# A change to a kernel

A Trainium2 kernel in Tile for eight cores. Each change is traced through the code before it is run; then its result is given, and at the end why.

## The inputs

From the reference program:

~~~python
kernel_name = 'mk_hybrid_d1_jaxref_r8_65cbdb'
~~~

The reference program's inputs, by name, type and shape, before any split over the cores:

~~~text
L0_attn_a_x: bfloat16 [2, 1024, 128]
L0_attn_a_W_qk: bfloat16 [128, 2048]
L0_attn_a_W_out: bfloat16 [1024, 128]
L0_attn_b_W_in: bfloat16 [128, 512]
L0_attn_b_b_in: bfloat16 [512]
L0_attn_b_conv_w: bfloat16 [256, 3]
L0_attn_b_conv_b: bfloat16 [256]
L0_attn_b_W_dt: bfloat16 [256, 64]
L0_attn_b_b_dt: bfloat16 [64]
L0_attn_b_W_B: bfloat16 [256, 64]
L0_attn_b_b_B: bfloat16 [64]
L0_attn_b_W_C: bfloat16 [256, 64]
L0_attn_b_b_C: bfloat16 [64]
L0_attn_b_W_si: bfloat16 [64, 256]
L0_attn_b_b_si: bfloat16 [256]
L0_attn_b_D: bfloat16 [256]
L0_attn_b_W_out: bfloat16 [256, 128]
L0_attn_b_b_out: bfloat16 [128]
L0_ffn_gate_w: bfloat16 [128, 16]
L0_ffn_gate_b: bfloat16 [16]
L0_ffn_shared_wg: bfloat16 [128, 64]
L0_ffn_shared_wu: bfloat16 [128, 64]
L0_ffn_shared_wd: bfloat16 [64, 128]
L0_ffn_experts_wg: bfloat16 [16, 128, 64]
L0_ffn_experts_wu: bfloat16 [16, 128, 64]
L0_ffn_experts_wd: bfloat16 [16, 64, 128]
~~~

## The kernel

This version passes the check below.

~~~python
import contextlib
import concourse.bass as bass
from concourse import mybir
from concourse.expressions import smax
BF = mybir.dt.bfloat16
F32 = mybir.dt.float32
ACT = mybir.ActivationFunctionType
OP = mybir.AluOpType
PSUM = bass.MemoryType.PSUM
ENG = mybir.EngineType
ORDERED = {ENG.PE, ENG.Activation, ENG.DVE, ENG.Pool}
def input_shard_spec():
    return {"L0_attn_a_x": ("core_a", None, None)}
def rsqrt(nc, out, var, half):
    nc.vector.tensor_scalar(out=out, in0=var, scalar1=1e-5, scalar2=None, op0=OP.add)
    nc.gpsimd.tensor_tensor(out=out, in0=out, in1=half, op=OP.pow)
def layer_norm(nc, pool, x, out, half):
    st = pool.tile([128, 2, 6], F32, name="lnst")
    mv = pool.tile([128, 2, 2], F32, name="lnmv")
    rs = pool.tile([128, 2], F32, name="lnrs")
    for t in range(2):
        nc.vector.bn_stats(out=st[:, t, :], in_=x[:, t, :])
        nc.vector.bn_aggr(out=mv[:, t, :], in_=st[:, t, :])
        rsqrt(nc, rs[:, t:t + 1], mv[:, t, 1:2], half[:, 0:1])
    for t in range(2):
        nc.vector.tensor_scalar(out=out[:, t, :], in0=x[:, t, :], scalar1=mv[:, t, 0:1], scalar2=rs[:, t:t + 1], op0=OP.subtract, op1=OP.mult)
def warm_pe(nc, warm, bank, n):
    for k in range(n):
        nc.tensor.matmul(bank, lhsT=warm[:, 0:128], rhs=warm[:], start=True, stop=True)
def kernel(tc, ins, outs):
    nc = tc.nc
    x = ins["L0_attn_a_x"]
    out = outs[0]
    W = {k.replace("L0_attn_a_", "a_").replace("L0_attn_b_", "b_").replace("L0_ffn_", "f_"): (v[:, :, :] if len(v.shape) == 3 else v[:, :] if len(v.shape) == 2 else v[:]) for k, v in ins.items()}
    es = contextlib.ExitStack()
    with es:
        cp = es.enter_context(tc.tile_pool(name="const", bufs=1))
        wk = es.enter_context(tc.tile_pool(name="work", bufs=2))
        js = nc.sync.partition_id() % 4
        xk = cp.tile([128, 8, 128], BF, name="xk")
        xs = x[0].rearrange("(kb p) c -> p kb c", p=128)
        nc.sync.dma_start(out=xk[:, 0:4, :], in_=xs[:, 0:4, :])
        nc.scalar.dma_start(out=xk[:, 4:8, :], in_=xs[:, 4:8, :])
        wqk = cp.tile([128, 2048], BF, name="wqk")
        nc.scalar.dma_start(out=wqk[:, 1024:2048], in_=W["a_W_qk"][:, 1024:2048])
        nc.sync.dma_start(out=wqk[:, 0:1024], in_=W["a_W_qk"][:, 0:1024])
        xo = cp.tile([128, 2, 128], BF, name="xo")
        xv = x[0].rearrange("(i m) c -> i m c", m=128)[:, bass.ds(js * 32, 32), :].rearrange("i (r t) c -> i r (t c)", t=2)
        nc.sync.dma_start(out=xo[:].rearrange("p t c -> p (t c)"), in_=xv)
        def load(name, shape, src):
            t = cp.tile(shape, BF, name=name)
            nc.sync.dma_start(out=t[:], in_=src)
            return t
        wo = load("wo", [128, 8, 128], W["a_W_out"].rearrange("(g r) o -> r g o", r=128))
        win = load("win", [128, 512], W["b_W_in"])
        cwb = cp.tile([128, 256, 3], BF, name="cwb")
        nc.sync.dma_start(out=cwb[:], in_=W["b_conv_w"].rearrange("i k -> (i k)").partition_broadcast(128).rearrange("p (i k) -> p i k", k=3))
        binr = load("binr", [1, 256], W["b_b_in"][0:256].rearrange("(o i) -> o i", o=1))
        convb, bing, binm, Dc, bsi = (load(n, [128, 2], s.rearrange("(h p) -> p h", p=128)) for n, s in (
            ("convb", W["b_conv_b"]), ("bing", W["b_b_in"][256:512]), ("binm", W["b_b_in"][0:256]), ("Dc", W["b_D"]), ("bsi", W["b_b_si"])))
        cw = load("cw", [128, 2, 3], W["b_conv_w"].rearrange("(h p) k -> p h k", p=128))
        bdt = load("bdt", [64, 1], W["b_b_dt"].rearrange("(p o) -> p o", o=1))
        bBr, bCr = (load(n, [1, 64], W["b_b_" + n[1]].rearrange("(o i) -> o i", o=1)) for n in ("bBr", "bCr"))
        wdt, wB, wC = (load("w" + n, [128, 2, 64], W["b_W_" + n].rearrange("(h p) s -> p h s", p=128)) for n in ("dt", "B", "C"))
        wsi = load("wsi", [64, 256], W["b_W_si"])
        wob = load("wob", [128, 2, 128], W["b_W_out"].rearrange("(h p) o -> p h o", p=128))
        bob = load("bob", [128, 128], W["b_b_out"].partition_broadcast(128))
        gw = load("gw", [128, 16], W["f_gate_w"])
        gbias = load("gbias", [128, 16], W["f_gate_b"].partition_broadcast(128))
        swg = load("swg", [128, 64], W["f_shared_wg"])
        swu = load("swu", [128, 64], W["f_shared_wu"])
        swd = load("swd", [64, 128], W["f_shared_wd"])
        ewg = load("ewg", [128, 16, 64], W["f_experts_wg"].rearrange("e d i -> d e i"))
        ewu = load("ewu", [128, 16, 64], W["f_experts_wu"].rearrange("e d i -> d e i"))
        ewd = load("ewd", [128, 8, 128], W["f_experts_wd"].rearrange("(p e) i o -> (e i) p o", e=2))
        hal = cp.tile([128, 8, 16], BF, name="hal")
        allc = cp.tile([64, 8, 16], F32, name="allc")
        every = cp.tile([128, 8, 256], BF, name="every")
        with tc.manual_schedule(engines=ORDERED):
            pid = nc.vector.partition_id()
            jv = pid % 4
            bv = pid // 4
            warm = cp.tile([128, 512], BF, name="warm")
            nc.vector.memset(warm[:], 0.0)
            ident = cp.tile([128, 128], BF, name="ident")
            nc.gpsimd.memset(ident[:], 0.0)
            nc.gpsimd.affine_select(out=ident[:], in_=ident[:], compare_op=OP.not_equal, fill=1.0, base=0, pattern=[[-1, 128]], channel_multiplier=1)
            half = cp.tile([128, 4], F32, name="half")
            nc.gpsimd.memset(half[:], -0.5)
            xn = cp.tile([128, 8, 128], BF, name="xn")
            nc.gpsimd.memset(xn[:, :, 0:1], 1.0)
            cmat = cp.tile([128, 128], BF, name="cmat")
            nc.vector.tensor_copy(out=cmat[:], in_=ident[:])
            nc.vector.memset(cmat[0:1, :], -1.0)
            nc.vector.memset(cmat[0:1, 0:1], 0.0)
            mfull = cp.tile([128, 128], BF, name="mfull")
            nc.gpsimd.memset(mfull[:], 1.0)
            nc.gpsimd.affine_select(out=mfull[:], in_=mfull[:], compare_op=OP.is_ge, fill=0.0, base=0, pattern=[[1, 128]], channel_multiplier=-1)
            mask = cp.tile([128, 2, 2, 16], BF, name="mask")
            def make_mask():
                for k in range(2):
                    nc.vector.tensor_copy(out=mask[:, k, :, :], in_=mfull[:, bass.ds(jv * 32, 32)].rearrange("p (r t) -> p t r", t=2))
            def early_constants():
                nc.gpsimd.memset(sel[:], 0.0)
                sv = sel[:].rearrange("k p (f i) -> k (p f) i", f=2)
                nc.gpsimd.affine_select(out=sv, in_=sv, compare_op=OP.not_equal, fill=1.0, base=0, pattern=[[-1, 16], [0, 64]], channel_multiplier=1)
                nc.gpsimd.tensor_copy(out=identf[:], in_=ident[:])
                prep_steps[0]()
            identf = cp.tile([128, 128], F32, name="identf")
            gwf = cp.tile([128, 16], F32, name="gwf")
            sel = cp.tile([16, 8, 128], BF, name="sel")
            prep = dict(win=win, cwb=cwb, binr=binr, convb=convb, bing=bing, binm=binm, Dc=Dc, bsi=bsi, cw=cw, bdt=bdt, bBr=bBr, bCr=bCr,
                        wdt=wdt, wB=wB, wC=wC, wsi=wsi, wob=wob, bob=bob, ident=ident, half=half, warm=warm)
            x1 = cp.tile([128, 2, 128], F32, name="x1")
            prep_steps = ssm_prep(tc, cp, prep, jv, bv, gw, gwf)
            side = {14 + k: [f] for k, f in enumerate(prep_steps[1:])}
            attention(tc, cp, wk, xk, xn, wqk, wo, ident, cmat, mask, warm, xo, x1, jv, half, make_mask, early_constants, side, identf)
            ffnw = (gwf, gbias, swg, swu, swd, ewg, ewu, ewd, ident, identf, sel, half, warm)
            x2 = cp.tile([128, 2, 128], F32, name="x2")
            x3 = cp.tile([128, 2, 128], F32, name="x3")
            x4 = cp.tile([128, 2, 128], BF, name="x4")
            with tc.collective(replica_groups=[list(range(8))], shared_outs=[hal[:], allc[:], every[:]], sems=3) as cc:
                def gather(k, dst, src):
                    inc = cc.remote_dma_broadcast_einops(dst[:], src, remote_sem=cc.sems[k], repeat="R p f -> S p R f")
                    cc.wait_inc(cc.sems[k], inc, acquire=[dst[:]])
                ffn(tc, wk, x1, x2, ffnw, "f1")
                ssm(tc, wk, x2, x3, prep, lambda s: gather(0, hal, s), lambda s: gather(1, allc, s), hal, allc)
                ffn(tc, wk, x3, x4, ffnw, "f2")
                gather(2, every, x4[:].rearrange("p t c -> p (t c)"))
            ov = out.rearrange("b (i j r t) c -> b j i r (t c)", i=8, j=4, r=16)
            for r in range(8):
                (nc.gpsimd, nc.sync, nc.gpsimd, nc.scalar)[r % 4].dma_start(out=ov[r // 4][r % 4], in_=every[:, r, :])
def attention(tc, cp, wk, xk, xn, wqk, wo, ident, cmat, mask, warm, xo, x1, jv, half, make_mask, early_constants, side, identf):
    nc = tc.nc
    xnT = cp.tile([128, 1024], BF, name="xnT")
    wqT = cp.tile([128, 8, 128], BF, name="wqT")
    wkT = cp.tile([128, 8, 128], BF, name="wkT")
    A = cp.tile([128, 16, 128], BF, name="A")
    Bx = cp.tile([128, 16, 130], BF, name="Bx")
    qA = cp.tile([128, 8, 8, 2, 32], BF, name="qA")
    xq = cp.tile([128, 8, 2, 16], BF, name="xq")
    with tc.tile_pool(name="sp", bufs=4, space=PSUM) as sp, \
            tc.tile_pool(name="up", bufs=2, space=PSUM) as up, \
            tc.tile_pool(name="ptp", bufs=6) as ptp, \
            tc.tile_pool(name="usp", bufs=3) as usp, \
            tc.tile_pool(name="rcp", bufs=4) as rcp:
        def bank(dt=F32):
            return sp.tile([128, 512] if dt == F32 else [128, 1024], dt, name="S")
        copies = {"a": nc.scalar.copy, "v": nc.vector.tensor_copy}
        def wt(dst, off, half, eng):
            wp = bank()
            for k in range(4):
                c = off + (4 * half + k) * 128
                nc.tensor.matmul(wp[:, 128 * k:128 * k + 128], lhsT=wqk[:, c:c + 128], rhs=cmat[:], start=True, stop=True)
            copies[eng](out=dst[:, 4 * half:4 * half + 4, :], in_=wp[:].rearrange("p (a b) -> p a b", b=128))
        def prod(dst, lhs, rhs, g, eng):
            wp = bank()
            for k in range(4):
                h = 8 * (g // 2) + 2 * k + g % 2
                r = slice(64 * (h % 2), 64 * (h % 2) + 64)
                nc.tensor.matmul(wp[:, 128 * k:128 * k + 128], lhsT=lhs[r, h // 2, :], rhs=rhs[r, h // 2, :], start=True, stop=True)
            copies[eng](out=dst[:, 8 * (g // 2) + g % 2:8 * (g // 2) + 8:2, 0:128], in_=wp[:].rearrange("p (a b) -> p a b", b=128))
        def queries(p, eng):
            qp = bank()
            for k in range(2):
                nc.tensor.matmul(qp[:, 256 * k:256 * k + 256], lhsT=A[:, 2 * p + k, :], rhs=xq[:].rearrange("p i t r -> p (i t r)"), start=True, stop=True)
            copies[eng](out=qA[:, p, :, :, :].rearrange("p i h q -> p h i q"), in_=qp[:].rearrange("p (h i q) -> p h i q", h=2, i=8))
        def first_queries():
            for k, eng in ((0, "v"), (1, "a")):
                qp = bank()
                nc.tensor.matmul(qp[:, 0:256], lhsT=A[:, k, :], rhs=xq[:].rearrange("p i t r -> p (i t r)"), start=True, stop=True)
                copies[eng](out=qA[:, 0, :, k, :], in_=qp[:, 0:256].rearrange("p (i q) -> p i q", i=8))
        wps = up.tile([128, 512], F32, name="U")
        def dummies(n):
            for k in range(n):
                nc.tensor.matmul(wps[:], lhsT=warm[:, 0:128], rhs=warm[:], start=True, stop=True)
        dummies(9)
        st = wk.tile([128, 8, 6], F32, name="kst")
        mv = wk.tile([128, 8, 2], F32, name="kmv")
        rs = wk.tile([128, 8], F32, name="krs")
        for hf in range(2):
            g = slice(4 * hf, 4 * hf + 4)
            for k in range(4 * hf, 4 * hf + 4):
                nc.vector.bn_stats(out=st[:, k, :], in_=xk[:, k, :])
            for k in range(4 * hf, 4 * hf + 4):
                nc.vector.bn_aggr(out=mv[:, k, :], in_=st[:, k, :])
            rsqrt(nc, rs[:, g], mv[:, g, 1], half[:])
        def normalize(hf):
            for k in range(4 * hf, 4 * hf + 4):
                nc.vector.tensor_scalar(out=xn[:, k, 1:128], in0=xk[:, k, 1:128], scalar1=mv[:, k, 0:1], scalar2=rs[:, k:k + 1], op0=OP.subtract, op1=OP.mult)
        def trans(hf):
            tp = bank(BF)
            for k in range(4):
                nc.tensor.transpose(out=tp[:, 128 * k:128 * k + 128], in_=xn[:, 4 * hf + k, :], identity=ident[:])
            copies["av"[hf]](out=xnT[:, 512 * hf:512 * hf + 512], in_=tp[:, 0:512])
        wt(wkT, 1024, 0, "a")
        make_mask()
        wt(wqT, 0, 0, "a")
        normalize(0)
        early_constants()
        dummies(2)
        trans(0)
        normalize(1)
        prod(A, wqT, wkT, 0, "a")
        dummies(2)
        trans(1)
        prod(A, wqT, wkT, 1, "a")
        xqs = xnT[:].rearrange("p (i m) -> p i m", m=128)[:, :, bass.ds(jv * 32, 32)].rearrange("p i (r t) -> p i t r", t=2)
        nc.vector.tensor_copy(out=xq[:], in_=xqs)
        dummies(1)
        first_queries()
        nc.gpsimd.memset(Bx[:, :, 128:130], 0.0)
        nc.gpsimd.memset(Bx[0:1, :, 128:129], 1.0)
        blocks = [(p, kbs) for p in range(8) for kbs in ((0,), (7, 1), (6, 2), (5, 3), (4,))]
        S, P, U, UZ = {}, {}, {}, {}
        def score(b, ceil=None):
            p, kbs = blocks[b]
            S[b] = bank()
            o = 0
            for kb in kbs:
                n = 512 - 64 * kb
                nc.tensor.matmul(S[b][:, o:o + n], lhsT=xnT[:, 128 * kb:128 * kb + 128], rhs=qA[:, p, kb:8, :, :].rearrange("p i h q -> p (i h q)"), start=True, stop=True)
                o += n
            P[b] = ptp.tile([128, 512], BF, name="P")
            nc.scalar.activation(out=P[b][:, 0:o], in_=S[b][:, 0:o], func=ACT.Exp, scale=0.125)
            m64 = mask[:].rearrange("p k t r -> p (k t r)")
            if ceil is not None:
                o = 0
                for kb in kbs:
                    nc.vector.tensor_tensor(out=P[b][:, o:o + 64], in0=P[b][:, o:o + 64], in1=ceil[:], op=OP.min)
                    o += 512 - 64 * kb
            elif len(kbs) == 1:
                nc.gpsimd.tensor_tensor(out=P[b][:, 0:64], in0=P[b][:, 0:64], in1=m64, op=OP.mult)
            else:
                n = 512 - 64 * kbs[0]
                d = P[b][:, 0:2 * n].rearrange("p (a c) -> p a c", c=n)[:, :, 0:64]
                nc.gpsimd.tensor_tensor(out=d, in0=d, in1=m64.unsqueeze(1).to_broadcast([128, 2, 64]), op=OP.mult)
        def values(b):
            p, kbs = blocks[b]
            if kbs[0] == 0:
                U[p] = up.tile([128, 512], F32, name="U")
            o = 0
            for kb in kbs:
                n = 512 - 64 * kb
                nc.tensor.matmul(U[p][:, 64 * kb:512], lhsT=xn[:, kb, :], rhs=P[b][:, o:o + n], start=(kb == 0), stop=(kb == 4), skip_group_check=True)
                o += n
            if kbs[0] == 4:
                us = usp.tile([128, 4, 8, 16], BF, name="us")
                nc.vector.tensor_copy(out=us[:].rearrange("p a i r -> p i a r"), in_=U[p][:].rearrange("p (i a r) -> p i a r", i=8, a=4))
                UZ[p] = us
        def project(p, k):
            h = 2 * p + k
            zt = up.tile([128, 2, 129], F32, name="Z")
            for t in range(2):
                nc.tensor.matmul(zt[:, t, :], lhsT=UZ[p][:, 2 * k + t, :, :].rearrange("p i r -> p (i r)"), rhs=Bx[:, h, 0:129], start=True, stop=True)
            rc = rcp.tile([128, 2], F32, name="rc")
            nc.vector.reciprocal(out=rc[:], in_=zt[:, :, 128])
            for t in range(2):
                nc.vector.scalar_tensor_tensor(out=x1[:, t, :], in0=zt[:, t, 0:128], scalar=rc[:, t:t + 1], in1=(xo if h == 0 else x1)[:, t, :], op0=OP.mult, op1=OP.add)
        for b in range(3):
            score(b)
        extra = {0: [lambda: queries(1, "v")], 1: [lambda: prod(Bx, wkT, wo, 0, "v")], 2: [lambda: prod(Bx, wkT, wo, 1, "v")],
                 3: [lambda: wt(wkT, 1024, 1, "a")], 4: [lambda: wt(wqT, 0, 1, "v")], 5: [lambda: queries(2, "v")],
                 7: [lambda: prod(A, wqT, wkT, 2, "a")], 8: [lambda: queries(3, "v")], 9: [lambda: prod(A, wqT, wkT, 3, "a")],
                 11: [lambda: prod(Bx, wkT, wo, 2, "a")], 12: [lambda: prod(Bx, wkT, wo, 3, "v")]}
        for p in range(4, 8):
            extra.setdefault(5 * p - 7, []).append(lambda p=p: queries(p, "v"))
        for b, fs in side.items():
            extra.setdefault(b, []).extend(fs)
        flag = {}
        def norm_products(g):
            if g == 0:
                flag["G"] = bank()
            for h in range(8 * g, 8 * g + 8):
                nc.tensor.matmul(flag["G"][:, 0:128], lhsT=A[:, h, :], rhs=A[:, h, :], start=(h == 0), stop=(h == 15), skip_group_check=True)
        def norm_trace():
            sq = wk.tile([128, 128], F32, name="sq")
            flag["tr"] = wk.tile([128, 1], F32, name="tr")
            nc.vector.scalar_tensor_tensor(out=sq[:], in0=flag["G"][:, 0:128], scalar=1.0, in1=identf[:], op0=OP.mult, op1=OP.mult, accum_out=flag["tr"][:])
        def norm_flag():
            one = bank()
            nc.tensor.matmul(one[0:1, 0:1], lhsT=flag["tr"][:], rhs=onesf[:], start=True, stop=True)
            fi = wk.tile([1, 1], mybir.dt.int32, name="fi")
            nc.vector.tensor_scalar(out=fi[:], in0=one[0:1, 0:1], scalar1=16.0, scalar2=None, op0=OP.is_le)
            flag["fi"] = fi
        def norm_load():
            flag["v"] = nc.values_load(flag["fi"][:], engines=list(ORDERED), min_val=0, max_val=1)
        onesf = wk.tile([128, 1], F32, name="onesf")
        nc.gpsimd.memset(onesf[:], 1.0)
        extra.setdefault(29, []).append(lambda: norm_products(0))
        extra.setdefault(30, []).append(lambda: norm_products(1))
        extra.setdefault(30, []).append(norm_trace)
        extra.setdefault(31, []).append(norm_flag)
        extra.setdefault(34, []).append(norm_load)
        for b in range(len(blocks)):
            for f in extra.get(b, []):
                f()
            if b + 3 < len(blocks):
                score(b + 3)
            values(b)
            if b >= 7 and b % 5 in (2, 3):
                project(b // 5 - 1, b % 5 - 2)
        def next_table():
            nc.scalar.activation(out=warm[0:1, 1:2], in_=P[len(blocks) - 1][0:1, 0:1], func=ACT.Silu)
        next_table()
        for k in range(2):
            project(7, k)
        def subtract_maxima():
            kidx = cp.tile([128, 1024], F32, name="kidx")
            nc.gpsimd.iota(kidx[:], pattern=[[1, 1024]], base=0, channel_multiplier=0, allow_small_or_imprecise_dtypes=True)
            trow = cp.tile([1, 2, 8, 16], F32, name="trow")
            nc.vector.tensor_copy(out=trow[:].rearrange("p t i r -> p i t r"), in_=kidx[0:1, :].rearrange("p (i m) -> p i m", m=128)[:, :, bass.ds(jv * 32, 32)].rearrange("p i (r t) -> p i t r", t=2))
            later = cp.tile([128, 2, 1024], F32, name="later")
            for t in range(2):
                tk = bank()
                nc.tensor.matmul(tk[:, 0:1], lhsT=trow[:, t, :, :].rearrange("p i r -> p (i r)"), rhs=onesf[0:1, :], start=True, stop=True)
                tok = rcp.tile([128, 1], F32, name="tok")
                nc.vector.tensor_scalar(out=tok[:], in0=tk[:, 0:1], scalar1=0.5, scalar2=None, op0=OP.add)
                nc.vector.tensor_scalar(out=later[:, t, :], in0=kidx[:], scalar1=tok[:], scalar2=-1e30, op0=OP.is_gt, op1=OP.mult)
            for p in range(8):
                for k in range(2):
                    for t in range(2):
                        qs = qA[:, p, :, k, 16 * t:16 * t + 16]
                        qc = ptp.tile([128, 8, 16], BF, name="qc")
                        nc.vector.tensor_copy(out=qc[:], in_=qs)
                        ms = ptp.tile([128, 1024], F32, name="ms")
                        for hf in range(2):
                            sb = bank()
                            nc.tensor.matmul(sb[:], lhsT=qc[:].rearrange("p i r -> p (i r)"), rhs=xnT[:, 512 * hf:512 * hf + 512], start=True, stop=True)
                            nc.vector.tensor_tensor(out=ms[:, 512 * hf:512 * hf + 512], in0=sb[:], in1=later[:, t, 512 * hf:512 * hf + 512], op=OP.add)
                        m = rcp.tile([128, 1], F32, name="m")
                        nc.vector.reduce_max(out=m[:], in_=ms[:], axis=mybir.AxisListType.X)
                        mt = bank()
                        nc.tensor.matmul(mt[0:1, 0:128], lhsT=m[:], rhs=identf[:], start=True, stop=True)
                        nc.vector.tensor_scalar(out=qA[0:1, p, :, k, 16 * t:16 * t + 16], in0=mt[0:1, 0:128].rearrange("p (i r) -> p i r", r=16), scalar1=-1.0, scalar2=None, op0=OP.mult)
        with tc.If(flag["v"] < 1):
            subtract_maxima()
            ceil = cp.tile([128, 64], BF, name="ceil")
            nc.vector.tensor_scalar(out=ceil[:], in0=mask[:].rearrange("p k t r -> p (k t r)"), scalar1=3e38, scalar2=None, op0=OP.mult)
            for b in range(len(blocks)):
                score(b, ceil)
                values(b)
                if b % 5 == 4:
                    for k in range(2):
                        project(b // 5, k)
            next_table()
def ffn(tc, wk, xin, xout, weights, name):
    nc = tc.nc
    gwf, gbias, swg, swu, swd, ewg, ewu, ewd, ident, identf, sel, half, warm = weights
    with tc.tile_pool(name=name + "s", bufs=1) as fp, \
            tc.tile_pool(name=name + "w", bufs=4) as fw, \
            tc.tile_pool(name=name + "p", bufs=6, space=PSUM) as ps, \
            tc.tile_pool(name=name + "q", bufs=1, space=PSUM) as ps1:
        def bank():
            return ps.tile([128, 512], F32, name="k")
        yp = ps1.tile([128, 2, 128], F32, name="yp")
        ys = ps1.tile([128, 2, 128], F32, name="ys")
        warm_pe(nc, warm, bank()[:], 9)
        h = fp.tile([128, 2, 128], F32, name="h")
        layer_norm(nc, wk, xin, h, half)
        hT = fp.tile([128, 256], BF, name="hT")
        hTf = fp.tile([128, 256], F32, name="hTf")
        tps = [bank() for t in range(2)]
        for t in range(2):
            nc.tensor.transpose(out=tps[t][:, 0:128], in_=h[:, t, :], identity=identf[:])
        cs = [slice(0, 128), slice(128, 256)]
        nc.vector.tensor_copy(out=hTf[:, cs[0]], in_=tps[0][:, 0:128])
        nc.scalar.copy(out=hT[:, cs[1]], in_=tps[1][:, 0:128])
        nc.vector.tensor_copy(out=hTf[:, cs[1]], in_=tps[1][:, 0:128])
        nc.scalar.copy(out=hT[:, cs[0]], in_=tps[0][:, 0:128])
        rp = bank()
        for t in range(2):
            nc.tensor.matmul(rp[:, 16 * t:16 * t + 16], lhsT=hTf[:, cs[t]], rhs=gwf[:], start=True, stop=True)
        sh = bank()
        nc.tensor.matmul(sh[0:64, 0:256], lhsT=swg[:], rhs=hT[:], start=True, stop=True)
        nc.tensor.matmul(sh[0:64, 256:512], lhsT=swu[:], rhs=hT[:], start=True, stop=True)
        gu = {}
        def up(q):
            gu[q] = (bank(), bank())
            for w, dst in ((ewg, gu[q][0]), (ewu, gu[q][1])):
                for k in range(2):
                    p = 2 * q + k
                    nc.tensor.matmul(dst[:, 256 * k:256 * k + 256], lhsT=w[:, 2 * p:2 * p + 2, :].rearrange("p a b -> p (a b)"), rhs=hT[:], start=True, stop=True)
        sg, ag = {}, {}
        def silu(q):
            sg[q] = fw.tile([128, 512], BF, name="sg")
            nc.scalar.activation(out=sg[q][:], in_=gu[q][0][:], func=ACT.Silu)
        def times_u(q, eng):
            ag[q] = fw.tile([128, 512], BF, name="ag")
            eng.tensor_tensor(out=ag[q][:], in0=sg[q][:], in1=gu[q][1][:], op=OP.mult)
        up(0)
        up(1)
        z = fp.tile([128, 2, 16], F32, name="z")
        nc.vector.tensor_tensor(out=z[:], in0=rp[:, 0:32].rearrange("p (t e) -> p t e", t=2), in1=gbias[:].unsqueeze(1).to_broadcast([128, 2, 16]), op=OP.add)
        th = fp.tile([128, 2, 16], F32, name="th")
        nc.scalar.activation(out=th[:], in_=z[:], func=ACT.Tanh, scale=0.5)
        nc.gpsimd.tensor_scalar(out=th[:], in0=th[:], scalar1=0.5, scalar2=0.5, op0=OP.mult, op1=OP.add)
        sgs = fp.tile([64, 256], BF, name="sgs")
        nc.scalar.activation(out=sgs[:], in_=sh[0:64, 0:256], func=ACT.Silu)
        res = fp.tile([128, 2, 128], F32, name="res")
        nc.gpsimd.tensor_tensor(out=res[:], in0=xin[:], in1=h[:], op=OP.add)
        top = fp.tile([128, 2, 8], F32, name="top")
        rep = fp.tile([128, 2, 16], F32, name="rep")
        for t in range(2):
            nc.vector.max(out=top[:, t, :], in_=z[:, t, :])
        nc.vector.memset(top[:, :, 2:8], -3e38)
        for t in range(2):
            nc.vector.match_replace(out=rep[:, t, :], in_to_replace=top[:, t, :], in_values=z[:, t, :], imm_value=3e38)
        den = fp.tile([128, 2], F32, name="den")
        G = fp.tile([128, 2, 16], BF, name="G")
        for t in range(2):
            nc.vector.scalar_tensor_tensor(out=G[:, t, :], in0=rep[:, t, :], scalar=3e38, in1=th[:, t, :], op0=OP.is_ge, op1=OP.mult, accum_out=den[:, t:t + 1])
        silu(0)
        silu(1)
        gp = ps.tile([128, 1024], BF, name="k")
        for t in range(2):
            nc.tensor.transpose(out=gp[0:16, 128 * t:128 * t + 128], in_=G[:, t, :], identity=ident[:])
        up(2)
        times_u(0, nc.vector)
        GT = fp.tile([16, 256], BF, name="GT")
        nc.vector.tensor_copy(out=GT[:], in_=gp[0:16, 0:256])
        silu(2)
        asd = fp.tile([64, 256], BF, name="asd")
        nc.vector.tensor_tensor(out=asd[:], in0=sgs[:], in1=sh[0:64, 256:512], op=OP.mult)
        bc = {}
        def gate(q):
            bc[q] = bank()
            for k in range(2):
                nc.tensor.matmul(bc[q][:, 256 * k:256 * k + 256], lhsT=sel[:, 2 * q + k, :], rhs=GT[:], start=True, stop=True)
        gate(0)
        up(3)
        times_u(1, nc.vector)
        gate(1)
        for t in range(2):
            nc.tensor.matmul(ys[:, t, :], lhsT=asd[:, cs[t]], rhs=swd[:], start=(t == 0), stop=(t == 1), skip_group_check=True)
        a, gb = {}, {}
        def times_gate(q, eng):
            a[q] = fw.tile([128, 512], BF, name="a")
            eng.tensor_tensor(out=a[q][:], in0=ag[q][:], in1=gb[q][:], op=OP.mult)
        def copy_gate(q):
            gb[q] = fw.tile([128, 512], BF, name="gb")
            nc.scalar.copy(out=gb[q][:], in_=bc[q][:])
        def down(q):
            for k in range(2):
                for t in range(2):
                    nc.tensor.matmul(yp[:, t, :], lhsT=a[q][:, 256 * k + 128 * t:256 * k + 128 * t + 128], rhs=ewd[:, 2 * q + k, :], start=(q == 1 and k == 0 and t == 0), stop=(q == 3 and k == 1), skip_group_check=True)
        copy_gate(0)
        silu(3)
        times_gate(0, nc.gpsimd)
        copy_gate(1)
        times_u(2, nc.vector)
        times_gate(1, nc.vector)
        gate(2)
        copy_gate(2)
        times_u(3, nc.vector)
        down(1)
        gate(3)
        copy_gate(3)
        times_gate(2, nc.vector)
        nc.vector.tensor_scalar(out=den[:], in0=den[:], scalar1=1e-37, scalar2=None, op0=OP.max)
        down(0)
        down(2)
        times_gate(3, nc.vector)
        nc.vector.reciprocal(out=den[:], in_=den[:])
        nc.vector.tensor_tensor(out=res[:], in0=ys[:], in1=res[:], op=OP.add)
        down(3)
        for t in range(2):
            nc.vector.scalar_tensor_tensor(out=xout[:, t, :], in0=yp[:, t, :], scalar=den[:, t:t + 1], in1=res[:, t, :], op0=OP.mult, op1=OP.add)
def ssm_prep(tc, cp, d, jv, bv, gw, gwf):
    nc = tc.nc
    T = lambda shape, dt, name: d.setdefault(name, cp.tile(shape, dt, name=name))
    wtap, btap, fb = T([128, 3, 256], BF, "wtap"), T([1, 3, 256], BF, "btap"), T([128, 12], F32, "fb")
    wBh, bBh, woh = T([128, 2, 64], BF, "wBh"), T([1, 64], BF, "bBh"), T([128, 2, 128], BF, "woh")
    o64, c64, ones = T([64, 64], BF, "o64"), T([64, 64], BF, "c64"), T([1, 256], BF, "ones")
    zc, am, ast = T([64, 33], F32, "zc"), T([64, 8, 32], F32, "am"), T([64, 8, 32], F32, "ast")
    vfull, vhalo, vneg = T([128, 4, 8, 2], BF, "vfull"), T([128, 8, 2], BF, "vhalo"), T([1, 8, 2], BF, "vneg")
    wsic = T([64, 256], BF, "wsic")
    def constants():
        nc.gpsimd.memset(o64[:], 1.0 / 64)
        nc.gpsimd.tensor_tensor(out=c64[:], in0=d["ident"][0:64, 0:64], in1=o64[:], op=OP.subtract)
        nc.gpsimd.memset(ones[:], 1.0)
        nc.gpsimd.memset(zc[:], 0.0)
        nc.gpsimd.memset(am[:, :, 0:1], 0.0)
        nc.gpsimd.memset(ast[:], 0.0)
        nc.gpsimd.memset(vfull[:], 1.0)
        nc.gpsimd.memset(vfull[:, 0, 0, :], 0.0)
    def registers():
        d["off"] = nc.vector.snap(smax(16 * (bv * 4 + (jv + 3) % 4) - 2 * smax(1 - jv, 0), 0), min_val=0, max_val=112)
        d["b4"] = nc.vector.snap(bv * 4, min_val=0, max_val=4)
        d["jv"] = nc.vector.snap(jv, min_val=0, max_val=3)
        nc.vector.tensor_copy(out=vhalo[:], in_=vfull[:, bass.ds(d["jv"], 1), :, :].rearrange("p o i r -> p (o i) r"))
        nc.vector.tensor_scalar(out=vneg[:], in0=vhalo[0:1], scalar1=1.0, scalar2=None, op0=OP.subtract)
    def taps(k):
        nc.vector.tensor_tensor(out=wtap[:, k, :], in0=d["win"][:, 0:256], in1=d["cwb"][:, :, k], op=OP.mult)
        if k < 2:
            nc.vector.tensor_tensor(out=btap[:, k, :], in0=d["binr"][:], in1=d["cwb"][0:1, :, k], op=OP.mult)
    def halves():
        nc.vector.tensor_scalar(out=wBh[:], in0=d["wB"][:], scalar1=0.5, scalar2=None, op0=OP.mult)
        nc.vector.tensor_scalar(out=bBh[:], in0=d["bBr"][:], scalar1=0.5, scalar2=None, op0=OP.mult)
        nc.vector.tensor_scalar(out=woh[:], in0=d["wob"][:], scalar1=0.5, scalar2=None, op0=OP.mult)
    def biases(k):
        ts = nc.vector.tensor_scalar
        if k == 0:
            nc.vector.tensor_tensor(out=fb[:, 10:12], in0=d["cw"][:, :, 0], in1=d["cw"][:, :, 1], op=OP.add)
            ts(out=fb[:, 6:8], in0=d["bing"][:], scalar1=0.5, scalar2=None, op0=OP.mult)
        elif k == 1:
            nc.vector.tensor_tensor(out=fb[:, 10:12], in0=fb[:, 10:12], in1=d["cw"][:, :, 2], op=OP.add)
            ts(out=fb[0:64, 8:9], in0=d["bdt"][:], scalar1=0.5, scalar2=None, op0=OP.mult)
        elif k == 2:
            nc.vector.tensor_tensor(out=fb[:, 10:12], in0=fb[:, 10:12], in1=d["binm"][:], op=OP.mult)
            nc.vector.tensor_copy(out=fb[:, 2:4], in_=d["Dc"][:])
            nc.vector.tensor_copy(out=gwf[:], in_=gw[:])
        else:
            nc.vector.tensor_tensor(out=fb[:, 0:2], in0=fb[:, 10:12], in1=d["convb"][:], op=OP.add)
            nc.vector.tensor_copy(out=fb[:, 4:6], in_=d["bsi"][:])
    return ([constants, registers] + [lambda k=k: taps(k) for k in range(3)] + [halves] + [lambda k=k: biases(k) for k in range(4)])
def ssm(tc, wk, x2, x3, w, send_halo, send_state, hal, allc):
    nc = tc.nc
    fb, am, ast, zc, woh = w["fb"], w["am"], w["ast"], w["zc"], w["woh"]
    with tc.tile_pool(name="ss", bufs=1) as sp, tc.tile_pool(name="ssp", bufs=1, space=PSUM) as ps:
        wsp = ps.tile([64, 256], F32, name="pA")
        nc.tensor.matmul(wsp[:], lhsT=w["c64"][:], rhs=w["wsi"][:], start=True, stop=True)
        nc.scalar.copy(out=w["wsic"][:], in_=wsp[:])
        warm_pe(nc, w["warm"], ps.tile([128, 512], F32, name="pE")[:], 6)
        h = sp.tile([128, 2, 128], BF, name="h")
        layer_norm(nc, wk, x2, h, w["half"])
        tp = ps.tile([128, 2, 128], BF, name="pB")
        for t in range(2):
            nc.tensor.transpose(out=tp[:, t, :], in_=h[:, t, :], identity=w["ident"][:])
        hm = sp.tile([128, 8, 2], BF, name="hm")
        nc.vector.tensor_copy(out=hm[:].rearrange("p i t -> p t i"), in_=tp[:].rearrange("p t (i r) -> p t i r", r=16)[:, :, :, 15])
        send_halo(hm[:].rearrange("p i t -> p (i t)"))
        x2b = sp.tile([128, 2, 128], F32, name="x2b")
        nc.gpsimd.tensor_tensor(out=x2b[:], in0=x2[:], in1=w["bob"][:].unsqueeze(1).to_broadcast([128, 2, 128]), op=OP.add)
        hT = sp.tile([128, 8, 34], BF, name="hT")
        nc.scalar.copy(out=hT[:, :, 2:34].rearrange("p i (r t) -> p t i r", t=2), in_=tp[:].rearrange("p t (i r) -> p t i r", r=16))
        xp = [ps.tile([128, 8, 32], F32, name="pC"), ps.tile([128, 8, 32], F32, name="pG")]
        xm = sp.tile([128, 2, 256], BF, name="xm")
        nc.vector.tensor_tensor(out=hT[:, :, 0:2], in0=hal[:].rearrange("p a b -> p (a b)")[:, bass.ds(w["off"], 16)].rearrange("p (i r) -> p i r", r=2), in1=w["vhalo"][:], op=OP.mult)
        for hh in range(2):
            c = slice(128 * hh, 128 * hh + 128)
            for k in (2, 1, 0):
                nc.tensor.matmul(xp[hh][:, :, 2 - k:32], lhsT=w["wtap"][:, k, c], rhs=hT[:, :, 2:32 + k], start=(k == 2), stop=False, skip_group_check=True)
                if k < 2:
                    nc.tensor.matmul(xp[hh][:, :, 0:2 - k], lhsT=w["btap"][:, k, c], rhs=w["vneg"][:, :, k:2], start=False, stop=False, skip_group_check=True)
            for k in (1, 0):
                nc.tensor.matmul(xp[hh][:, :, 0:2 - k], lhsT=w["wtap"][:, k, c], rhs=hT[:, :, k:2], start=False, stop=(k == 0), skip_group_check=True)
            nc.scalar.activation(out=xm[:, hh, :], in_=xp[hh][:].rearrange("p i r -> p (i r)"), func=ACT.Silu, bias=fb[:, hh:hh + 1])
        bp = ps.tile([64, 256], F32, name="pE")
        cpp = ps.tile([64, 256], F32, name="pF")
        nc.tensor.matmul(bp[:], lhsT=w["bBh"][:], rhs=w["ones"][:], start=True, stop=False)
        nc.tensor.matmul(cpp[:], lhsT=w["bCr"][:], rhs=w["ones"][:], start=True, stop=False)
        gp = ps.tile([128, 2, 256], F32, name="pD")
        tg = sp.tile([128, 2, 256], BF, name="tg")
        dp = ps.tile([64, 256], F32, name="pA")
        for dst, wt in ((dp, "wdt"), (bp, "wBh"), (cpp, "wC")):
            for hh in range(2):
                nc.tensor.matmul(dst[:], lhsT=w[wt][:, hh, :], rhs=xm[:, hh, :], start=(hh == 0 and dst is dp), stop=(hh == 1))
        for hh in range(2):
            nc.tensor.matmul(gp[:, hh, :], lhsT=w["win"][:, 256 + 128 * hh:384 + 128 * hh], rhs=hT[:, :, 2:34], start=True, stop=True)
        t_ = sp.tile([64, 8, 32], F32, name="t_")
        fl = lambda v: v.rearrange("p i r -> p (i r)")
        nc.scalar.activation(out=fl(t_[:]), in_=dp[:], func=ACT.Tanh, scale=0.5, bias=fb[0:64, 8:9])
        bt = sp.tile([64, 8, 32], F32, name="bt")
        pl = sp.tile([64, 2, 8, 32], F32, name="pl")
        nc.vector.tensor_scalar(out=am[:, :, 1:32], in0=t_[:, :, 1:32], scalar1=-0.5, scalar2=0.5, op0=OP.mult, op1=OP.add)
        nc.gpsimd.tensor_scalar(out=ast[:, :, 0:1], in0=t_[:, :, 0:1], scalar1=-0.5, scalar2=0.5, op0=OP.mult, op1=OP.add)
        nc.vector.scalar_tensor_tensor(out=fl(bt[:]), in0=fl(t_[:]), scalar=1.0, in1=bp[:], op0=OP.add, op1=OP.mult)
        nc.vector.tensor_tensor_scan(out=fl(pl[:, 0]), data0=fl(am[:]), data1=fl(ast[:]), initial=0.0, op0=OP.mult, op1=OP.add)
        nc.vector.tensor_tensor_scan(out=fl(pl[:, 1]), data0=fl(am[:]), data1=fl(bt[:]), initial=0.0, op0=OP.mult, op1=OP.add)
        mine = sp.tile([64, 2, 8], F32, name="mine")
        nc.vector.tensor_copy(out=mine[:], in_=pl[:, :, :, 31])
        send_state(mine[:].rearrange("p a i -> p (a i)"))
        dx = sp.tile([128, 2, 256], BF, name="dx")
        qx = sp.tile([128, 2, 256], BF, name="qx")
        for hh in range(2):
            nc.scalar.activation(out=tg[:, hh, :], in_=gp[:, hh, :], func=ACT.Tanh, scale=0.5, bias=fb[:, 6 + hh:7 + hh])
        for hh in range(2):
            nc.scalar.activation(out=dx[:, hh, :], in_=xm[:, hh, :], func=ACT.Identity, scale=fb[:, 2 + hh:3 + hh], bias=fb[:, 4 + hh:5 + hh])
        sg = sp.tile([128, 2, 256], BF, name="sg")
        nc.vector.tensor_scalar(out=sg[:], in0=tg[:], scalar1=1.0, scalar2=None, op0=OP.add)
        nc.vector.tensor_tensor(out=qx[:], in0=dx[:], in1=sg[:], op=OP.mult)
        pc = sp.tile([64, 16, 4], F32, name="pc")
        nc.vector.tensor_copy(out=pc[:], in_=allc[:, bass.ds(w["b4"], 4), :].rearrange("p j f -> p f j"))
        nc.vector.tensor_tensor_scan(out=zc[:, 1:33], data0=pc[:, 0:8, :].rearrange("p i j -> p (i j)"), data1=pc[:, 8:16, :].rearrange("p i j -> p (i j)"), initial=0.0, op0=OP.mult, op1=OP.add)
        cin = sp.tile([64, 8], F32, name="cin")
        nc.vector.tensor_tensor(out=cin[:], in0=ast[:, :, 0], in1=zc[:, 0:32].rearrange("p (i j) -> p i j", j=4)[:, :, bass.ds(w["jv"], 1)].rearrange("p i o -> p (i o)"), op=OP.mult)
        nc.vector.tensor_tensor(out=bt[:, :, 0], in0=bt[:, :, 0], in1=cin[:], op=OP.add)
        stt = sp.tile([64, 8, 32], F32, name="stt")
        nc.vector.tensor_tensor_scan(out=fl(stt[:]), data0=fl(am[:]), data1=fl(bt[:]), initial=0.0, op0=OP.mult, op1=OP.add)
        y = sp.tile([64, 256], BF, name="y")
        nc.vector.tensor_tensor(out=y[:], in0=fl(stt[:]), in1=cpp[:], op=OP.mult)
        qo = ps.tile([128, 2, 128], F32, name="pD")
        for t in range(2):
            for hh in range(2):
                nc.tensor.matmul(qo[:, t, :], lhsT=qx[:, hh, t:256:2], rhs=woh[:, hh, :], start=(hh == 0), stop=(hh == 1))
        warm_pe(nc, w["warm"], ps.tile([128, 512], F32, name="pB")[:], 6)
        yc = ps.tile([64, 256], F32, name="pA")
        nc.tensor.matmul(yc[:], lhsT=w["c64"][:], rhs=y[:], start=True, stop=True)
        sip = ps.tile([128, 2, 256], F32, name="pC")
        for hh in range(2):
            nc.tensor.matmul(sip[:, hh, :], lhsT=w["wsic"][:, 128 * hh:128 * hh + 128], rhs=y[:], start=True, stop=True)
        y3 = sp.tile([128, 2, 256], BF, name="y3")
        ysq = sp.tile([64, 256], BF, name="ysq")
        nc.scalar.activation(out=ysq[:], in_=yc[:], func=ACT.Square)
        nc.vector.tensor_tensor(out=x2b[:], in0=qo[:], in1=x2b[:], op=OP.add)
        vp = ps.tile([128, 2], F32, name="pE")
        for t in range(2):
            nc.tensor.matmul(vp[:, t:t + 1], lhsT=ysq[:, t:256:2], rhs=w["o64"][:, 0:1], start=(t == 0), stop=(t == 1), skip_group_check=True)
        rs = sp.tile([128, 2], F32, name="rs")
        nc.vector.tensor_tensor(out=y3[:, 0, :], in0=sip[:, 0, :], in1=sg[:, 0, :], op=OP.mult)
        rsqrt(nc, rs[:], vp[:], w["half"][:, 0:2])
        nc.vector.tensor_tensor(out=y3[:, 1, :], in0=sip[:, 1, :], in1=sg[:, 1, :], op=OP.mult)
        yo = ps.tile([128, 2, 128], F32, name="pF")
        for t in range(2):
            for hh in range(2):
                nc.tensor.matmul(yo[:, t, :], lhsT=y3[:, hh, t:256:2], rhs=woh[:, hh, :], start=(hh == 0), stop=(hh == 1))
        for t in range(2):
            nc.vector.scalar_tensor_tensor(out=x3[:, t, :], in0=yo[:, t, :], scalar=rs[:, t:t + 1], in1=x2b[:, t, :], op0=OP.mult, op1=OP.add)
~~~

## The check

Each version is built for the chip and then run in the instruction-level simulator with its race detector on. The run must end, and the outputs must be finite and agree with the reference within bounds. A version can fail by a data race, a semaphore race, a deadlock, NaN or inf, wrong values, a read of memory that it has not written, or a refusal by the build. The simulator fills memory that was never written with NaN and refuses most reads of bytes that still belong to an earlier tile. Tile gives a tile its slot at its first write; tiles of one tag take their slots in the order in which the code first writes them, while other ready work may be reordered; a deadlock over slots is found when the kernel is built. The race detector takes semaphore waits and drains, with what follows from them, as order. Queue order serves between TensorE's matmuls and transposes, except in the row-tile case below; on another engine it does not order a compute instruction's write after an earlier compute instruction's read, whatever the distance. It also counts as data races, when nothing orders them, two engines on one PSUM bank and 32-partition quadrant, reads included; two matmuls from different row tiles of one tiling mode into one bank and quadrant; and two Pool instructions in which different Q7 cores both read or both write the same 16 partitions, the cores being counted from each operand's start partition. A wait on an engine's compute instruction covers its earlier compute instructions. Most reads of SBUF or PSUM bytes last written under another tensor's name are refused, padding included.

## Change 1, to the kernel above

~~~diff
--- before.py
+++ after.py
@@ -213,7 +213,7 @@
         nc.gpsimd.memset(Bx[0:1, :, 128:129], 1.0)
         blocks = [(p, kbs) for p in range(8) for kbs in ((0,), (7, 1), (6, 2), (5, 3), (4,))]
         S, P, U, UZ = {}, {}, {}, {}
-        def score(b, ceil=None):
+        def score(b):
             p, kbs = blocks[b]
             S[b] = bank()
             o = 0
@@ -224,12 +224,7 @@
             P[b] = ptp.tile([128, 512], BF, name="P")
             nc.scalar.activation(out=P[b][:, 0:o], in_=S[b][:, 0:o], func=ACT.Exp, scale=0.125)
             m64 = mask[:].rearrange("p k t r -> p (k t r)")
-            if ceil is not None:
-                o = 0
-                for kb in kbs:
-                    nc.vector.tensor_tensor(out=P[b][:, o:o + 64], in0=P[b][:, o:o + 64], in1=ceil[:], op=OP.min)
-                    o += 512 - 64 * kb
-            elif len(kbs) == 1:
+            if len(kbs) == 1:
                 nc.gpsimd.tensor_tensor(out=P[b][:, 0:64], in0=P[b][:, 0:64], in1=m64, op=OP.mult)
             else:
                 n = 512 - 64 * kbs[0]
@@ -249,14 +244,15 @@
                 nc.vector.tensor_copy(out=us[:].rearrange("p a i r -> p i a r"), in_=U[p][:].rearrange("p (i a r) -> p i a r", i=8, a=4))
                 UZ[p] = us
         def project(p, k):
-            h = 2 * p + k
+            normalized_output(UZ[p], k, Bx[:, 2 * p + k, 0:129], xo if p + k == 0 else x1)
+        def normalized_output(us, k, bh, acc):
             zt = up.tile([128, 2, 129], F32, name="Z")
             for t in range(2):
-                nc.tensor.matmul(zt[:, t, :], lhsT=UZ[p][:, 2 * k + t, :, :].rearrange("p i r -> p (i r)"), rhs=Bx[:, h, 0:129], start=True, stop=True)
+                nc.tensor.matmul(zt[:, t, :], lhsT=us[:, 2 * k + t, :, :].rearrange("p i r -> p (i r)"), rhs=bh, start=True, stop=True)
             rc = rcp.tile([128, 2], F32, name="rc")
             nc.vector.reciprocal(out=rc[:], in_=zt[:, :, 128])
             for t in range(2):
-                nc.vector.scalar_tensor_tensor(out=x1[:, t, :], in0=zt[:, t, 0:128], scalar=rc[:, t:t + 1], in1=(xo if h == 0 else x1)[:, t, :], op0=OP.mult, op1=OP.add)
+                nc.vector.scalar_tensor_tensor(out=x1[:, t, :], in0=zt[:, t, 0:128], scalar=rc[:, t:t + 1], in1=acc[:, t, :], op0=OP.mult, op1=OP.add)
         for b in range(3):
             score(b)
         extra = {0: [lambda: queries(1, "v")], 1: [lambda: prod(Bx, wkT, wo, 0, "v")], 2: [lambda: prod(Bx, wkT, wo, 1, "v")],
@@ -284,7 +280,7 @@
             nc.vector.tensor_scalar(out=fi[:], in0=one[0:1, 0:1], scalar1=16.0, scalar2=None, op0=OP.is_le)
             flag["fi"] = fi
         def norm_load():
-            flag["v"] = nc.values_load(flag["fi"][:], engines=list(ORDERED), min_val=0, max_val=1)
+            flag["v"] = nc.values_load(flag["fi"][:], engines=list(ORDERED) + [ENG.SP], min_val=0, max_val=1)
         onesf = wk.tile([128, 1], F32, name="onesf")
         nc.gpsimd.memset(onesf[:], 1.0)
         extra.setdefault(29, []).append(lambda: norm_products(0))
@@ -300,12 +296,12 @@
             values(b)
             if b >= 7 and b % 5 in (2, 3):
                 project(b // 5 - 1, b % 5 - 2)
-        def next_table():
-            nc.scalar.activation(out=warm[0:1, 1:2], in_=P[len(blocks) - 1][0:1, 0:1], func=ACT.Silu)
-        next_table()
+        def next_table(after):
+            nc.scalar.activation(out=warm[0:1, 1:2], in_=after, func=ACT.Silu)
+        next_table(P[len(blocks) - 1][0:1, 0:1])
         for k in range(2):
             project(7, k)
-        def subtract_maxima():
+        def with_maxima():
             kidx = cp.tile([128, 1024], F32, name="kidx")
             nc.gpsimd.iota(kidx[:], pattern=[[1, 1024]], base=0, channel_multiplier=0, allow_small_or_imprecise_dtypes=True)
             trow = cp.tile([1, 2, 8, 16], F32, name="trow")
@@ -317,12 +313,18 @@
                 tok = rcp.tile([128, 1], F32, name="tok")
                 nc.vector.tensor_scalar(out=tok[:], in0=tk[:, 0:1], scalar1=0.5, scalar2=None, op0=OP.add)
                 nc.vector.tensor_scalar(out=later[:, t, :], in0=kidx[:], scalar1=tok[:], scalar2=-1e30, op0=OP.is_gt, op1=OP.mult)
-            for p in range(8):
+            ceil = cp.tile([128, 64], BF, name="ceil")
+            nc.vector.tensor_scalar(out=ceil[:], in0=mask[:].rearrange("p k t r -> p (k t r)"), scalar1=3e38, scalar2=None, op0=OP.mult)
+            nc.vector.tensor_copy(out=x1[:], in_=xo[:])
+            with tc.For_i(0, 8, 1) as p:
+                qp = ptp.tile([128, 8, 2, 32], BF, name="qp")
+                nc.vector.tensor_copy(out=qp[:], in_=qA[:, bass.ds(p, 1), :, :, :].rearrange("p o i h q -> p (o i) h q"))
+                bp = ptp.tile([128, 2, 130], BF, name="bp")
+                nc.vector.tensor_copy(out=bp[:], in_=Bx[:, bass.ds(2 * p, 2), :])
                 for k in range(2):
                     for t in range(2):
-                        qs = qA[:, p, :, k, 16 * t:16 * t + 16]
                         qc = ptp.tile([128, 8, 16], BF, name="qc")
-                        nc.vector.tensor_copy(out=qc[:], in_=qs)
+                        nc.vector.tensor_copy(out=qc[:], in_=qp[:, :, k, 16 * t:16 * t + 16])
                         ms = ptp.tile([128, 1024], F32, name="ms")
                         for hf in range(2):
                             sb = bank()
@@ -332,18 +334,23 @@
                         nc.vector.reduce_max(out=m[:], in_=ms[:], axis=mybir.AxisListType.X)
                         mt = bank()
                         nc.tensor.matmul(mt[0:1, 0:128], lhsT=m[:], rhs=identf[:], start=True, stop=True)
-                        nc.vector.tensor_scalar(out=qA[0:1, p, :, k, 16 * t:16 * t + 16], in0=mt[0:1, 0:128].rearrange("p (i r) -> p i r", r=16), scalar1=-1.0, scalar2=None, op0=OP.mult)
+                        nc.vector.tensor_scalar(out=qp[0:1, :, k, 16 * t:16 * t + 16], in0=mt[0:1, 0:128].rearrange("p (i r) -> p i r", r=16), scalar1=-1.0, scalar2=None, op0=OP.mult)
+                Up = up.tile([128, 512], F32, name="U")
+                for kb in range(8):
+                    n = 512 - 64 * kb
+                    sb = bank()
+                    nc.tensor.matmul(sb[:, 0:n], lhsT=xnT[:, 128 * kb:128 * kb + 128], rhs=qp[:, kb:8, :, :].rearrange("p i h q -> p (i h q)"), start=True, stop=True)
+                    pb = ptp.tile([128, 512], BF, name="P")
+                    nc.scalar.activation(out=pb[:, 0:n], in_=sb[:, 0:n], func=ACT.Exp, scale=0.125)
+                    nc.vector.tensor_tensor(out=pb[:, 0:64], in0=pb[:, 0:64], in1=ceil[:], op=OP.min)
+                    nc.tensor.matmul(Up[:, 64 * kb:512], lhsT=xn[:, kb, :], rhs=pb[:, 0:n], start=(kb == 0), stop=(kb == 7), skip_group_check=True)
+                us = usp.tile([128, 4, 8, 16], BF, name="us")
+                nc.vector.tensor_copy(out=us[:].rearrange("p a i r -> p i a r"), in_=Up[:].rearrange("p (i a r) -> p i a r", i=8, a=4))
+                for k in range(2):
+                    normalized_output(us, k, bp[:, k, 0:129], x1)
         with tc.If(flag["v"] < 1):
-            subtract_maxima()
-            ceil = cp.tile([128, 64], BF, name="ceil")
-            nc.vector.tensor_scalar(out=ceil[:], in0=mask[:].rearrange("p k t r -> p (k t r)"), scalar1=3e38, scalar2=None, op0=OP.mult)
-            for b in range(len(blocks)):
-                score(b, ceil)
-                values(b)
-                if b % 5 == 4:
-                    for k in range(2):
-                        project(b // 5, k)
-            next_table()
+            with_maxima()
+            next_table(x1[0:1, 0, 0:1])
 def ffn(tc, wk, xin, xout, weights, name):
     nc = tc.nc
     gwf, gbias, swg, swu, swd, ewg, ewu, ewd, ident, identf, sel, half, warm = weights
~~~

### Trace

1. Hunks in the diff's order:
 - `score` loses `ceil` and its `min` arm.
 - `project` delegates to `normalized_output(us, k, bh, acc)` (tags Z, rc; tile `x1`).
 - `norm_load` adds `ENG.SP` to the engines that load the flag.
 - `next_table` takes its operand.
 - `subtract_maxima` becomes `with_maxima`: `ceil` moves in, `x1` is refilled from `xo`, and the loop over p becomes `tc.For_i(0, 8, 1)` with new ptp tags `qp` and `bp`.
 - The loop body then does its own scores, P, U, `us` and projection.
 - The `If` body calls it, then `next_table(x1[0:1, 0, 0:1])`.

2. `score` on the ordinary path. Every call before the `If` had `ceil=None`, so `len(kbs) == 1` selects as before. The only caller that passed `ceil` is deleted. No leftover use.

3. `project`. The old operand was `xo if h == 0 else x1`, with h = 2p+k. The new test is `p + k == 0`. Both are true only at p=0, k=0; p=0, k=1 gives 1 and takes `x1`. `UZ[p]` is read at the call, after `values` has stored it: `project(0, 0)` runs at b=7, and `UZ[0]` is set at b=4. `rhs=bh` is the same `Bx[:, h, 0:129]`. Unchanged arithmetic.

4. Could SP in the flag load create a wait cycle? SP's weight loads are all written before `manual_schedule`, and their sources are kernel inputs. The flag needs `fi`, which DVE writes from a PE result, which in turn needs early loads of SP and ACT and constants made on Pool and DVE. SP then waits for `fi` with nothing owed to the attention path behind it; its later output copy comes after the last gather. No cycle appears in the printed lines.

5. Why SP matters: the default back edge of a `For_i` is an all-engine barrier. The `If` was previously decided by PE, ACT, DVE and Pool alone. If SP had no value for `flag["v"]`, it could not follow the same path to the barrier. `engines=list(ORDERED) + [ENG.SP]` gives all five engines the value of the same `fi`. They branch alike, whichever way the data falls. The Trainium skill does not say how such a nest is emitted; nothing printed forbids it.

6. Loop index bounds. Trip p=0: `qA[:, 0:1]`, `Bx[:, 0:2]`. Trip 4: `qA[:, 4:5]`, `Bx[:, 8:10]`. Trip 7: `qA[:, 7:8]`, `Bx[:, 14:16]`, the last two of 16. The dynamic offsets occur only in DVE copies and only in the free dimension. `p o i h q -> p (o i) h q` gives 8×2×32, equal to `qp`. `bp` is 2×130, equal to the slice. All shapes agree.

7. Is everything read in the loop written first? `qA` pair 7 comes from `queries(7)` at b=28. `Bx` columns 0:128 of heads 8..15 come from `prod(Bx, ..., 2)` and `3` at b=11, 12, and heads 0..7 from b=1, 2. Columns 128:130 come from the Pool memsets before the blocks. So the whole 130-wide copy is initialised. `later`, `ceil`, `onesf` and `identf` are all written before the loop.

8. The maximum row. `cmat` column 0 is zero, so row 0 of `qA` is zero, and row 0 of `xnT` is one (`xn[:, :, 0:1]` is 1.0). `qc` copies a (k,t) slice of `qp`, then -m is written to `qp[0:1]` in that same slice only. Trip (0,0) writes q 0:16 of k=0; the last, (1,1), writes q 16:32 of k=1. No later slice reads a modified row. The overwrite follows the read through `qc` → PE → DVE max → PE → DVE, whose waits Tile emits, so this write after a read does not rest on the DVE queue.

9. Scores in the loop. kb=0: n=512, whole `qp`. kb=4: n=256, i=4..7. kb=7: n=64, i=7 only. Does the diagonal sit in columns 0:64? The slice begins at i=kb with 2×32 columns, ordered (h, t, r) as the mask is. `min` with `mask*3e38` gives zero at masked places, and leaves visible values, at most about one after subtracting the maximum. Values hold.

10. PSUM accumulation. kb=0 has `start` over all 512 columns of the `Up` bank, setting their bits; kb=1..7 add into 64·kb..512. The Trainium skill's PSUM page says a matmul without the first flag adds where the bit is set. The order 0..7 replaces 0,7,1,…,4, and stop moves to kb=7; the sum is the same. No second group uses that bank, since two live tiles never share one.

11. Slots and banks. sp has 4 banks; up has U×2 and Z×2: 8 in all, unchanged. Per trip S is first written 8 (maxima) + 4 (`mt`) + 8 (scores) = 20 times through 4 slots, each released by its DVE or ACT reader. P is written 8 times through 6 slots; the seventh needs only kb=0's matmul done. `ms`, `qc` and `m` are 4 each in 6, 6 and 4 slots. `Up` is held for the eight scores, but the other U slot is not needed. No tile waits on a later one. `flag["G"]` and the earlier P tiles have their last readers before the `If`.

12. Space. New: `qp` 1024 B × 6 and `bp` 520 B × 6, about 9 to 10 KiB. The const tiles come to roughly 90 KiB including `later` and `kidx`, and ptp to some 41 KiB. That is far from about 208 KiB.

13. The accumulator `x1`. The copy from `xo` casts bf16 to fp32 after the fast path's last write, an overlap Tile tracks by access history. Eight trips × two heads then add 16 terms, each reading the `x1` of the one before. The original residual is included once, as with h==0 before. Does the trip boundary order it? The barrier drains the engines.

14. `next_table(x1[0:1, 0, 0:1])` runs on ACT after the loop; `x1` is written there. It writes `warm[0:1, 1:2]` with a finite Silu, which feeds only discarded warm-up products. DVE operands are legal: `min` has both inputs at partition 0 in SBUF, and the projection takes one tensor from PSUM. Pool does no work in the loop, so its PSUM limit is untouched.

15. Weighing: no certain fault was found on either path. The riskiest new access is the dynamic loop inside the conditional, closed by the SP flag load of step 5. What remains is the unseen handling of a loop nested in `If` under the manual schedule. The version is expected to pass; a hang or a build refusal would be next.

Verdict before the run: it passes the check (chance of passing: 79 in 100).

### Result

The version passed the check.

## Why change 1 passed

A near version deadlocked:

~~~text
concourse.bass_interp.DeadlockException: Deadlock detected!
Tile P_992 (needed by I-917, BassTileLoopBlock from kernel.py::319) is waiting for a slot of tag 'P' (without tag= or offset=, a tile's tag is its name) of pool 'ptp' (bufs=6); only 1 of that tag's slots is held (by P_857), but this control-flow block can't start until as many are free as its body uses.
If the tiles on a line above must be live at the same time, raise bufs= for their tag or give some of them another tag.
Core 0, ins I-1054, InstActivation from kernel.py::300 deadlocked waiting for instruction I-917, BassTileLoopBlock from kernel.py::319 to start in instruction I-1054
[cut]
~~~

From that version to this one:

~~~diff
--- before.py
+++ after.py
@@ -297,7 +297,7 @@
             if b >= 7 and b % 5 in (2, 3):
                 project(b // 5 - 1, b % 5 - 2)
-        def next_table():
-            nc.scalar.activation(out=warm[0:1, 1:2], in_=P[len(blocks) - 1][0:1, 0:1], func=ACT.Silu)
-        next_table()
+        def next_table(after):
+            nc.scalar.activation(out=warm[0:1, 1:2], in_=after, func=ACT.Silu)
+        next_table(P[len(blocks) - 1][0:1, 0:1])
         for k in range(2):
             project(7, k)
@@ -351,5 +351,5 @@
         with tc.If(flag["v"] < 1):
             with_maxima()
-            next_table()
+            next_table(x1[0:1, 0, 0:1])
 def ffn(tc, wk, xin, xout, weights, name):
     nc = tc.nc
~~~

The place most easily broken is the use of the `P` tag around `with tc.For_i(0, 8, 1) as p:`. Each trip writes eight `pb` tiles (`name="P"`) into `ptp`, which has `bufs=6`, so the body uses all six slots. The rule comes from the message: a control-flow block "can't start until as many are free as its body uses". A single older `P` tile with a reader behind the loop is therefore enough to block it.

The near version had such a reader. Its `next_table()` after `with_maxima()` read `P[len(blocks) - 1][0:1, 0:1]`. That reader is I-1054, an InstActivation from kernel.py::300, which by the hunk header `@@ -297,7 +297,7 @@` is the activation in `next_table`. P_857, the one `P` slot held, must then be `P[39]`, although the message does not print the operand. The loop block I-917 waits for P_857's slot, and I-1054 waits for I-917 to start.

Here `next_table(x1[0:1, 0, 0:1])` reads a const tile that the loop itself updates. The last readers of `P[39]` are the mask, `values(39)` and the first `next_table(...)`, all before the `If`, so six slots can come free. In the earlier kernel the arm was unrolled Python: `score(b, ceil)` rebound `P[b]`, so `next_table()` read a tile made inside the arm, and no loop block stood between.

The near version deadlocks while being built, so nothing reaches a chip.

The trace in hindsight. The forecast was right. Step 11 decided it with "earlier P tiles have their last readers before the `If`", which is the fact the near version lacks. Its reasoning weighed only rotation inside a trip ("the seventh needs only kb=0's matmul done") and never that the block needs all six slots before it starts; step 14 did not link the new operand to that. Step 12 is false in "roughly 90 KiB": the const tiles, with `kidx`, `later`, `trow` and `ceil`, add up to about 78 KiB. The limit stays far off. Steps 5 and 15 left open how a loop inside `If` is emitted; the pass settles that it builds, but nothing printed shows whether the checked inputs entered the arm. No `For_i` in the arm with a flag load without `ENG.SP` is shown.

To carry over. When unrolled code becomes a Tile loop block, count the slots of each tag its body uses, and check that tiles of those tags made before the loop and still read after it, other than those the body itself uses, leave that many slots free.
